# A change to a kernel

A Trainium2 kernel in raw Bass for eight cores. Each change is traced through the code before it is run; then its result is given, and at the end why.

## The inputs

From the reference program:

~~~python
kernel_name = 'mk_prb_d1_jaxref_2048_6a91f2'
def setup_inputs(seed: int = 0):
    np.random.seed(seed)
    _w = jnp.asarray
    def _L0_attn_setup():
        import jax, jax.numpy as jnp
        import numpy as np
        DIM = 2048
        N_HEADS = 32
        N_KV_HEADS = 8
        ROPE_THETA = 10000.0
        def _rope(x, theta):
            B, N, H, D = x.shape
            freq = theta ** (-(jnp.arange(D // 2, dtype=jnp.float32) * (2.0 / D)))
            phase = jnp.arange(N, dtype=jnp.float32)[:, None] * freq[None, :]
            c = jnp.cos(phase)[None, :, None, :]
            s = jnp.sin(phase)[None, :, None, :]
            x0, x1 = (x[..., 0::2], x[..., 1::2])
            return jnp.stack([x0 * c - x1 * s, x0 * s + x1 * c], axis=-1).reshape(B, N, H, D)
        key = jax.random.key(seed)
        k0, k1, k2, k3, k4 = jax.random.split(key, 5)
        B, N = (2, 1024)
        kv_dim = DIM // (N_HEADS // N_KV_HEADS)
        return {'x': jax.random.normal(k0, (B, N, DIM), jnp.float32), 'wq': jax.random.normal(k1, (DIM, DIM), jnp.float32) * 0.02, 'wk': jax.random.normal(k2, (DIM, kv_dim), jnp.float32) * 0.02, 'wv': jax.random.normal(k3, (DIM, kv_dim), jnp.float32) * 0.02, 'wo': jax.random.normal(k4, (DIM, DIM), jnp.float32) * 0.02}
    _L0_attn_in = _L0_attn_setup()
    def _L0_ffn_setup():
        import jax, jax.numpy as jnp
        import numpy as np
        EPS = 1e-05
        def _quant_weight(w):
            scale = jnp.mean(jnp.abs(w)) + EPS
            wq = jnp.clip(jnp.round(w / scale), -1.0, 1.0)
            return (wq, scale)
        def _quant_act(x):
            s = jnp.max(jnp.abs(x), axis=-1, keepdims=True) / 127.0 + EPS
            xq = jnp.clip(jnp.round(x / s), -128.0, 127.0)
            return (xq, s)
        def _qlinear(x, w):
            wq, ws = _quant_weight(w)
            xq, xs = _quant_act(x)
            y = jnp.einsum('bsi,oi->bso', xq, wq)
            return y * xs * ws
        key = jax.random.key(seed)
        k1, k2, k3, k4 = jax.random.split(key, 4)
        H, I = (2048, 8192)
        x = jax.random.normal(k1, (4, 4096, H), dtype=jnp.float32)
        w_gate = jax.random.normal(k2, (I, H), dtype=jnp.float32) * (1.0 / np.sqrt(H))
        w_up = jax.random.normal(k3, (I, H), dtype=jnp.float32) * (1.0 / np.sqrt(H))
        w_down = jax.random.normal(k4, (H, I), dtype=jnp.float32) * (1.0 / np.sqrt(I))
        return {'x': x, 'w_gate': w_gate, 'w_up': w_up, 'w_down': w_down}
    _L0_ffn_in = _L0_ffn_setup()
    _d = {
        "L0_attn_x": _L0_attn_in["x"],
        "L0_attn_wq": _L0_attn_in["wq"],
        "L0_attn_wk": _L0_attn_in["wk"],
        "L0_attn_wv": _L0_attn_in["wv"],
        "L0_attn_wo": _L0_attn_in["wo"],
        "L0_ffn_w_gate": _L0_ffn_in["w_gate"],
        "L0_ffn_w_up": _L0_ffn_in["w_up"],
        "L0_ffn_w_down": _L0_ffn_in["w_down"],
    }
    _x0 = _d["L0_attn_x"]
    _d["L0_attn_x"] = jax.random.normal(jax.random.fold_in(jax.random.key(seed), 1), (8, 2048, 2048), dtype=_x0.dtype)
    del _x0
    return _d
~~~

## The kernel

This version passes the check below. Parts that the changes do not touch are left out, as marked.

~~~python
import numpy as np
import ml_dtypes
import concourse.bass as bass
import concourse.mybir as mybir
from concourse.bass_utils import run_bass_kernel_spmd
F32 = mybir.dt.float32
BF16 = mybir.dt.bfloat16
F16 = mybir.dt.float16
F8 = mybir.dt.float8e4
AF = mybir.ActivationFunctionType
ALU = mybir.AluOpType
AXX = mybir.AxisListType.X
T = 2048
D = 2048
KV = 512
I = 8192
NH = 32
NKV = 8
NT = 16
NP = 4
NU = NT * NP
DC = 16
ICN = 64
MAGIC = float(np.float32(1.5 * 2.0 ** 23))
NEG = -1.0e30
WN = float(2048 * 8192)
_NC_CACHE = {}
def n_max(u):
    return u // NP + 1
# ... lines 30 to 43 stand in the diff
    if t < 0:
        return 2
    u, s = BLK[t]
    nx = n_max(u + 1) if u + 1 < NU else 0
    return min(ST0[min(u + 3, NU)], ST0[u + 1] + -(-(s + 1) * nx // n_max(u)) + 3, NB)
def weighted_count(t):
    if t < 0:
        return 0
    u, s = BLK[t]
    return max(ST0[u] + s - 1 - (1 if s == 2 else 0), 0)
def maxima_of(t):
    return BLK[max_count(t - 1):max_count(t)]
def weighted_of(t):
    return BLK[weighted_count(t - 1):weighted_count(t)]
def last_maxima(t):
    return [v for v, s in maxima_of(t) if s == n_max(v) - 1] if t >= 0 else []
def last_weighted(t):
    return [v for v, s in weighted_of(t) if s == n_max(v) - 1] if t >= 0 else []
def shift_of(t):
    return [v for back in (1, 2) for v in last_maxima(t - back) if min(t - back + 2, ST0[v] - 1) == t]
def key_flip(u):
    i, p = u // NP, u % NP
    return i + 1 < NT and p == (1 if i <= 1 else 2)
def ring_uses():
# ... lines 68 to 86 left out
    for t, (u, s) in enumerate(BLK):
        i, p = u // NP, u % NP
# ... lines 89 to 91 left out
        if s == 0 and u + 3 < NU:
            use("q", u + 3)
        if s == side_step(u) and i + 1 < NT:
# ... lines 95 to 104 left out
        if s == n_max(u) - 1:
            if key_flip(u):
                use("kt", i + 1)
            if u + 3 < NU:
# ... lines 109 to 112 left out
def rope_uses():
    r = {("k", 0): 0, ("q", 0): 1, ("q", 1): 2, ("q", 2): 3}
    for u in range(NU):
        if u + 3 < NU:
            r["q", u + 3] = len(r)
        if u % NP == 1 and u // NP + 1 < NT:
            r["k", u // NP + 1] = len(r)
# ... lines 120 to 123 left out
NS = 64
SWEEPS = ("a1", "b", "a6", "c5", "a7", "c3", "a4")
WFORM = {"a1": 0, "b": 2, "a6": 5, "c5": 4, "a7": 6, "c3": 1, "a4": 3}
XFORM = {"a1": 3, "b": 4, "a6": 1, "c5": 0, "a7": 2, "c3": 5, "a4": 6}
HSWEEPS = ("a1", "d4", "b", "a6", "c5", "a7", "c3")
HFORM = {"d4": 3, "a1": 0, "b": 2, "a6": 5, "c5": 4, "a7": 6, "c3": 7}
DFORM = {"d4": 1, "a1": 0, "b": 2, "a6": 5, "c5": 4, "a7": 6, "c3": 3}
NA = 16
def down_jobs(st):
    return range(-(-max(st - NA - 1, 0) * NS // (NS - NA - 1)), -(-max(st - NA, 0) * NS // (NS - NA - 1)))
def by_scalar(n):
    return n < 32 and n % 5 in (1, 3)
def scalar_rounded(n):
    return sum(by_scalar(m) for m in range(min(n, 31) + 1))
def vector_rounded(n):
    return n + 1 - scalar_rounded(n)
def pieces():
    at = {}
    for st in range(NS):
        if st + 1 < NS:
# ... lines 144 to 151 stand in the diff
    return at
PIECE = pieces()
def build_nc():
    nc = bass.Bass("TRN2", target_bir_lowering=False)
    x_d = nc.dram_tensor("x", [T, D], F32, kind="ExternalInput")
    wq_d = nc.dram_tensor("wq", [D, D], F32, kind="ExternalInput")
    wk_d = nc.dram_tensor("wk", [D, KV], F32, kind="ExternalInput")
    wv_d = nc.dram_tensor("wv", [D, KV], F32, kind="ExternalInput")
    wo_d = nc.dram_tensor("wo", [D, D], F32, kind="ExternalInput")
    wg_d = nc.dram_tensor("wgT", [D, I], F32, kind="ExternalInput")
    wu_d = nc.dram_tensor("wuT", [D, I], F32, kind="ExternalInput")
    wd_d = nc.dram_tensor("wdT", [I, D], F32, kind="ExternalInput")
    cs_d = nc.dram_tensor("cs", [128, NT * 96], F32, kind="ExternalInput")
    mask_d = nc.dram_tensor("mask", [128, 128], BF16, kind="ExternalInput")
    pm_d = nc.dram_tensor("maskT", [128, 128], BF16, kind="ExternalInput")
    bm_d = nc.dram_tensor("maskrow", [128, 512], BF16, kind="ExternalInput")
    id_d = nc.dram_tensor("ident", [128, 128], BF16, kind="ExternalInput")
    idf_d = nc.dram_tensor("identf", [128, 128], F32, kind="ExternalInput")
    y_d = nc.dram_tensor("y", [T, D], F32, kind="ExternalOutput")
    xqT_d = nc.dram_tensor("xqT_s", [128, DC * T], F16, kind="Internal")
# ... lines 172 to 176 left out
    sx_d = nc.dram_tensor("sx_s", [1, T], F32, kind="Internal")
    f_d = nc.dram_tensor("f_s", [1, T], F32, kind="Internal")
    A = nc.alloc_sbuf_tensor
    arena = A("arena", [128, 104192], BF16)
    def at(off, n, dt):
        ap = arena[:, off // 2:off // 2 + n * 4 // 2 if dt == F32 else off // 2 + (n if dt != F8 else n // 2)]
        return ap if dt == BF16 else ap.bitcast(dt)
    wbig = at(0, 32 * 1024, BF16)
    xbuf = at(161792, 2 * D, F32)
    f32a = at(178176, 2 * D, F32)
    csb = at(194560, 2048, BF16)
    atb = at(198656, 2048, BF16)
    stg0 = at(202752, 1024, F32)
    wrow = at(206848, 256, F32)[0:1, :]
    xform = tuple(at(k, 8 * 1024, F16) for k in (145408, 14336, 161792, 65536, 81920, 98304, 114688))
    rmgt = at(30720, 3 * 2 * 1024, F32)
    rm = rmgt[:, 0:2048]
    gt = tuple(rmgt[:, 2048 + 1024 * k:3072 + 1024 * k] for k in (0, 1, 3, 2))
    wslot = tuple(at(k, 7 * 1024, F16) for k in (131072, 0))
    sxb = at(55296, T, F32)
# ... lines 197 to 203 stand in the diff
    wdb = tuple(at(131072 + 8192 * k, 16 * 512, F8) for k in range(3))
    hst = tuple(at(155648 + 4096 * k, 1024, F32) for k in range(5))
    cp = tuple(at(176128 + 4096 * k, 1024, F32) for k in range(4))
    yt = tuple(at(192512 + 2048 * k, 512, F32) for k in range(4))
    fb = at(200704, 1024, F32)
    wq = at(0, 16 * 2048, BF16)
    wk = at(65536, 16 * 512, BF16)
    wv = at(81920, 16 * 512, BF16)
    kt = at(98304, 4 * 2048, BF16)
    vv = at(114688, 16 * 512, BF16)
    xs = at(131072, D, F32)
    xnb = at(139264, D, BF16)
    xqb = at(143360, D, BF16)
    xnT = (at(147456, D, BF16), at(151552, D, BF16))
    xqT = at(155648, D, F16)
    qf = (at(159744, 512, F32), at(161792, 512, F32))
    rot = at(163840, 512, F32)
    qb = (at(165888, 512, BF16), at(166912, 512, BF16))
    qT = (at(167936, 512, BF16), at(168960, 512, BF16), at(169984, 512, BF16), at(193792, 512, BF16))
    pT = tuple(at(171008 + 2048 * k, 1024, BF16) for k in range(4))
# ... lines 224 to 227 left out
    wpg = at(185344, 1024, F32)
    wpu = at(189440, 1024, F32)
# ... lines 230 to 250 left out
    wsums = A("wsums", [128, 384], F32)
    wred = A("wred", [128, 3], F32)
    wsum3 = A("wsum3", [128, 3], F32)
    wscl = A("wscl", [128, 3], F32)
    wsinv = A("wsinv", [128, 3], F32)
    sxwu = A("sxwu", [128, NT], F32)
    rowt = A("rowt", [16, 128], F32)
    hm, sh_all, shinv, fq, shwd = (wsums[:, k * NT:(k + 1) * NT] for k in range(5))
    nmagv = A("nmagv", [128, 1], F32)
    zerov = A("zerov", [128, 1], F32)
    magv = A("magv", [128, 1], F32)
    P = nc.alloc_psum_tensor
    pair = [P("pair%d" % k, [128, 1024], F32) for k in range(4)]
    pO, pL = pair[3][:, 0:512], pair[3][:, 512:1024]
    pA, pB = pair[0][:, 0:512], pair[0][:, 512:1024]
    pH = pair[3]
    S = nc.alloc_semaphore
    v_const, d_const, d_cs = S("v_const"), S("d_const"), S("d_cs")
    d_wk, d_wv, d_wq = S("d_wk"), S("d_wv"), [S("d_wq%d" % p) for p in range(NP)]
    full = [S("full%d" % k) for k in range(3)]
    free = [S("free%d" % k) for k in range(3)]
    d_x, v_var, s_rstd, v_negmr, s_xn = S("d_x"), S("v_var"), S("s_rstd"), S("v_negmr"), S("s_xn")
    v_sx, p_xnb, s_xr, v_xq, d_xqT = S("v_sx"), S("p_xnb"), S("s_xr"), S("v_xq"), S("d_xqT")
# ... lines 274 to 280 stand in the diff
    d_wo = [S("d_wo%d" % k) for k in range(4)]
    d_a = [S("d_a0"), S("d_a1")]
    d_x2 = [S("d_x20"), S("d_x21")]
    t_o, v_o, d_y1 = S("t_o"), S("v_o"), [S("d_y10"), S("d_y11")]
    d_raw = [S("d_raw%d" % k) for k in range(4)]
    v_xf = S("v_xf")
    d_g0, s_g0 = S("d_g0"), S("s_g0")
    d_st, s_pc, v_wj, v_wd, d_wdq = [S("d_st%d" % k) for k in range(3)], S("s_pc"), S("v_wj"), S("v_wd"), S("d_wdq")
    v_wf, t_p, s_cp, v_rd = S("v_wf"), S("t_p"), S("s_cp"), S("v_rd")
    v_gm, p_gm, s_sg, v_h, v_rm = S("v_gm"), S("p_gm"), S("s_sg"), S("v_h"), S("v_rm")
    d_h = [S("d_h%d" % k) for k in range(4)]
    t_rm, v_hm, v_f, t_fT, v_fT, d_fT = S("t_rm"), S("v_hm"), S("v_f"), S("t_fT"), S("v_fT"), S("d_fT")
    d_fb, d_hs, v_hs, v_hf = [S("d_fb0"), S("d_fb1")], [S("d_hs%d" % k) for k in range(5)], S("v_hs"), [S("v_hf%d" % k) for k in range(4)]
    v_hm0, s_hs, p_hm = S("v_hm0"), S("s_hs"), S("p_hm")
    d_wb, t_wb, t_ds, s_dc, v_dr = [S("d_wb%d" % k) for k in range(3)], S("t_wb"), S("t_ds"), S("s_dc"), S("v_dr")
    d_yl, v_y, d_y = [S("d_yl%d" % k) for k in range(4)], S("v_y"), [S("d_yo%d" % k) for k in range(4)]
    oab = (csb, atb)
    qbank = (pair[1][:, 0:512], pair[1][:, 512:1024])
    def pre_src(wt, k):
        return wt.ap().rearrange("(c p) o -> p c o", p=128)[:, k // 8, (k % 8) * 1024:(k % 8) * 1024 + 1024]
    def pre_down(k):
        return wd_d.ap().rearrange("(c p) o -> p c o", p=128)[:, k // 2, (k % 2) * 1024:(k % 2) * 1024 + 1024]
    def w_src(q, k):
        return (wg_d, wu_d)[q % 2].ap().rearrange("(c p) o -> p c o", p=128)[
# ... lines 305 to 333 left out
    def pe(t):
# ... lines 335 to 356 left out
        def queries(u):
            project(("q", u), u // NP, wq, 2048, (u % NP) * 512)
# ... lines 359 to 361 left out
        def causal(key, rows):
            for eo in range(2):
                t.matmul(bank(key, eo), identb[:], rows.unsqueeze(1).broadcast_to([128, 4, 128]), start=True, stop=False)
        def max_scores(u, s):
            i, p = u // NP, u % NP
# ... lines 367 to 385 left out
        def shift_rows(u):
# ... lines 387 to 389 left out
            t.matmul(bank(key), msh[u % 2], identb[:].unsqueeze(1).broadcast_to([128, 4, 128]),
                     start=True, stop=True).then_inc(filled(key))
        def scores(u, s):
            p, j = u % NP, key_block(u, s)
# ... lines 394 to 405 left out
        def weighted(u, s):
            p, j, n = u % NP, key_block(u, s), n_max(u)
# ... lines 408 to 445 left out
        for st, (u, s) in enumerate(BLK):
            i, p, n = u // NP, u % NP, n_max(u)
# ... lines 448 to 450 left out
            for v, b in weighted_of(st):
                if b == 0:
                    wait_read(t, ("v", v // NP))
                weighted(v, b)
            for v, b in maxima_of(st):
                if b == 0:
                    wait_read(t, ("qt", v))
                if b == v // NP:
                    wait_read(t, ("kt", b))
                max_scores(v, b)
            if s == 0 and u + 3 < NU:
# ... lines 462 to 467 left out
            if s == side_step(u) and i + 1 < NT:
# ... lines 469 to 476 left out
            if s == n - 1:
                if key_flip(u):
                    rot_flip(("kt", i + 1), ("k", i + 1))
                if u + 3 < NU:
# ... lines 481 to 485 left out
        t.wait_ge(v_ao, NU)
# ... lines 487 to 504 left out
        for st in range(NS):
            q = st
            A = pair[st % 2]
# ... lines 508 to 510 left out
            def sweep(name, dst, first):
# ... lines 512 to 517 left out
                ins.then_inc(t_p)
# ... lines 519 to 552 left out
            if st == NA:
                t.wait_ge(d_drow, 16)
                t.wait_ge(v_h, 4 * (NA // 2))
# ... lines 556 to 558 left out
            if st == NA:
                t.wait_ge(v_dscl, 1)
        t.wait_ge(v_rd, 3 * NS)
        t.wait_ge(v_h, 2 * NS)
        t.wait_ge(v_rm, NS)
# ... lines 564 to 569 left out
        t.wait_ge(v_fT, 1)
# ... lines 571 to 611 left out
    def dve(v):
# ... lines 613 to 630 left out
        def x_scale(i):
            v.wait_ge(s_xn, i + 1)
            v.reduce_max(xmax[:], xs, axis=AXX, apply_absolute_value=True)
# ... lines 634 to 662 left out
        def max_block(u, s):
            i = u // NP
            key = ("max", u, s)
            wait_full(v, key)
            if s < 4 * (i // 4):
                v.tensor_reduce(mx4[:, :, s % 4, s // 4], both(key).rearrange("p (e t) -> p e t", e=2),
                                AXX, ALU.max).then_inc(read(key))
# ... lines 670 to 672 left out
            v.tensor_reduce(mx3[:, :, slot], blk, AXX, ALU.max).then_inc(read(key))
        def shift_parts(u):
            i = u // NP
# ... lines 676 to 678 left out
            v.tensor_reduce(mfin[:], mx3[:, :, 0:i // 4 + i % 4 + 1], AXX, ALU.max)
# ... lines 680 to 692 left out
        def absum(k):
            v.wait_ge(d_pu, 16 * (k + 1))
            v.reduce_sum(wsums[:, 128 + k:129 + k], wpu, axis=AXX, apply_absolute_value=True).then_inc(v_abs)
# ... lines 696 to 710 left out
        xq_evict(0)
        x_stats(1)
        x_rstd(1)
        x_scale(1)
        x_quant(1)
        k_evict(0)
        q_evict(0)
        q_evict(1)
        q_evict(2)
        for w in range(2):
            max_block(w, 0)
            shift_parts(w)
            shift_evict(w)
        for st, (u, s) in enumerate(BLK):
            i, p, n = u // NP, u % NP, n_max(u)
            for w in last_weighted(st - 1):
                out_scale(w)
            for w, b in maxima_of(st):
                max_block(w, b)
                if b == n_max(w) - 1:
# ... lines 731 to 737 stand in the diff
                    x_evict(i + 1)
                if p == 2:
                    xq_evict(i + 1)
            if s == n - 1:
                if p == 1 and i + 2 < NT:
                    x_rstd(i + 2)
                if p == 2 and i + 2 < NT:
                    x_scale(i + 2)
                if p == 3 and i + 2 < NT:
                    x_quant(i + 2)
                if key_flip(u):
                    k_evict(i + 1)
                if u + 3 < NU:
                    q_evict(u + 3)
            for w in shift_of(st):
                shift_evict(w)
        for w in last_weighted(NB - 1):
            out_scale(w)
        out_scale(NU - 1)
        v.wait_ge(s_abs, 128)
        v.drain()
        for w in range(2):
            v.reduce_sum(wred[:, w:w + 1], wsums[:, w * 128:(w + 1) * 128], axis=AXX)
        v.drain().then_inc(v_wred)
        def shares(q, k):
            lo = wf(q, 2 * k)
            v.wait_ge(s_g0, 2 * k + 2) if q == 0 else v.wait_ge(s_pc, PIECE["w", q, 2 * k + 1] + 1)
# ... lines 765 to 775 left out
        for i in range(NT):
# ... lines 777 to 794 left out
            if i == 3:
                v.wait_ge(t_wsum, 1)
                pHv = pH[:, 0:256].rearrange("p (k t) -> p k t", t=2)
                for w in range(2):
                    v.reduce_sum(wsum3[:, w:w + 1], pHv[:, :, w], axis=AXX)
                v.drain()
                v.tensor_scalar(wscl[:, 0:2], wsum3[:, 0:2], 1.0 / WN, epsv[:], ALU.mult, ALU.add)
                v.drain()
                v.reciprocal(wsinv[:, 0:2], wscl[:, 0:2])
                v.tensor_scalar(sxwu[:], sx_all[:], wscl[:, 1:2], None, ALU.mult).then_inc(v_wscl)
                v.wait_ge(t_sxT, 1)
                v.tensor_copy(rowt[:], pair[2][0:16, 0:128]).then_inc(v_sxT)
            if i == 12:
                combine(0)
        for k in range(4):
            v.wait_ge(d_raw[k], 16)
        v.wait_ge(t_o, 4 * NT)
        v.drain()
        v.tensor_tensor(t2, b22, t1, ALU.subtract).then_inc(v_xf)
        v.tensor_tensor(t3, b22, b12, ALU.subtract).then_inc(v_xf)
        v.drain()
# ... lines 816 to 824 stand in the diff
            v.tensor_tensor(gt[k], src, gt[k], ALU.mult).then_inc(v_h)
        def running_max(b):
            v.drain()
            two = rmgt[:, 2048:6144].rearrange("p (k b t) -> p b t k", k=2, b=2)[:, b]
            half = rm[:, b * 1024:(b + 1) * 1024]
            v.reduce_max(ut[1], two, axis=AXX, apply_absolute_value=True)
            v.drain()
            v.tensor_tensor(half, ut[1], half, ALU.max).then_inc(v_rm)
        def corner(st, k, b, psum, cnt, order):
            n = st // 2
            dst = gt[k] if st % 2 == 0 else ut[k]
            v.wait_ge(t_p, 7 * st + cnt)
            v.wait_ge(s_cp, 3 * st + (1, 2, 3)[k])
            if st % 2 == 0 and n:
                v.wait_ge(d_h[k], 16 * n)
            v.tensor_tensor(dst, psum[:], ut[k], ALU.add).then_inc(v_rd)
            if st % 2:
                hidden(n, k, b, ut[k], order)
                if k == 1:
                    running_max(1)
        def last_corner(st):
            n = st // 2
            A = pair[st % 2]
            v.wait_ge(t_p, 7 * st + 7)
# ... lines 849 to 853 left out
                v.wait_ge(s_sg, 4 * n + 4)
                v.tensor_tensor(gt[3], A[:], gt[3], ALU.mult).then_inc(v_h)
                running_max(0)
        def down_share(j):
            v.wait_ge(s_pc, PIECE["d", j, 1] + 1)
            if j:
                v.wait_ge(d_wdq, 32 * j)
            v.tensor_scalar(wdf[0], wtmp, 1.0, -1.0, ALU.min, ALU.max, saturate=False).then_inc(v_wj)
            v.drain()
            v.tensor_tensor(df(4), df(1), df(0), ALU.subtract, saturate=False)
            v.tensor_tensor(df(6), df(3), df(1), ALU.subtract, saturate=False)
            v.drain()
            v.tensor_tensor(df(5), df(3), df(4), ALU.subtract, saturate=False)
            v.drain()
            v.tensor_tensor(df(1), df(2), df(5), ALU.subtract, saturate=False).then_inc(v_wd)
        for st in range(NS):
            A, B, C = pair[st % 2], pair[2], pair[3]
            if st:
                last_corner(st - 1)
# ... lines 873 to 882 stand in the diff
                shares(st + 1, 0)
                shares(st + 1, 1)
                combine(st + 1)
# ... lines 886 to 893 stand in the diff
                v.reduce_sum(wsum3[:, 2:3], pair[1][:, 0:128], axis=AXX)
                v.drain()
                v.tensor_scalar(wscl[:, 2:3], wsum3[:, 2:3], 1.0 / WN, epsv[:], ALU.mult, ALU.add)
                v.drain()
                v.reciprocal(wsinv[:, 2:3], wscl[:, 2:3]).then_inc(v_dscl)
        last_corner(NS - 1)
        v.wait_ge(t_rm, 1)
        v.reduce_max(hm[:, 0:8], pair[0].ap().rearrange("p (i t) -> p i t", t=128), axis=AXX)
        v.wait_ge(t_rm, 2)
        v.reduce_max(hm[:, 8:16], pair[1].ap().rearrange("p (i t) -> p i t", t=128), axis=AXX)
        v.drain()
        v.tensor_mul(hm[:], hm[:], sxwu[:])
        v.drain()
        v.tensor_scalar(sh_all[:], hm[:], 1.0 / 127.0, epsv[:], ALU.mult, ALU.add)
        v.drain()
        v.reciprocal(shinv[:], sh_all[:])
        v.tensor_scalar(shwd[:], sh_all[:], wscl[:, 2:3], None, ALU.mult)
        v.drain()
        v.tensor_mul(fq[:], shinv[:], sxwu[:]).then_inc(v_f)
        v.wait_ge(t_fT, 1)
        v.tensor_copy(rowt[:], pair[2][0:16, 0:128]).then_inc(v_fT)
        def h_round(g, lo, hi):
            fbg = fb[:, (g % 2) * 512:(g % 2) * 512 + 512]
            for j in range(lo, hi):
# ... lines 918 to 921 left out
                if n < 32:
                    v.wait_ge(d_hs[n % 5], 16 * (n // 5 + 1))
                    v.tensor_tensor(slot, slot, fbg.unsqueeze(1).broadcast_to([128, 2, 512]), ALU.mult).then_inc(v_hm0)
# ... lines 925 to 952 left out
        v.wait_ge(d_fb[0], 16)
# ... lines 954 to 981 left out
    def act(s):
# ... lines 983 to 996 left out
            wait_full(s, key)
            if r >= 2:
                s.wait_ge(p_rope, r - 1)
            s.activation(qf[r % 2], bank(key), AF.Copy, scale=scale).then_inc(read(key))
        def v_evict(i):
            wait_full(s, ("v", i))
            s.activation(vv[:, i * 512:(i + 1) * 512], bank(("v", i)), AF.Copy).then_inc(read(("v", i)))
        def weights(u, k):
            g = ST0[u] + k
            wait_full(s, ("exp", u, k))
            if g >= 4:
                s.wait_ge(t_av, g - 3)
            s.activation(pT[g % 4], both(("exp", u, k)), AF.Exp).then_inc(read(("exp", u, k)))
        def inverse_sum(u):
            s.wait_ge(t_av, ST0[u + 1])
            if u:
                s.wait_ge(v_ao, u)
            s.activation(linv, pL[:], AF.Ln)
            s.drain()
# ... lines 1016 to 1022 stand in the diff
        for i in range(2):
            x_rstd(i)
            x_norm(i)
            x_round(i)
        rot_evict(("k", 0), 1.0)
        rot_evict(("q", 0), 0.125)
        v_evict(0)
        rot_evict(("q", 1), 0.125)
        rot_evict(("q", 2), 0.125)
        for st, (u, b) in enumerate(BLK):
            i, p, n = u // NP, u % NP, n_max(u)
# ... lines 1034 to 1040 stand in the diff
            if b == side_step(u) and i + 1 < NT:
                if p == 1:
                    rot_evict(("k", i + 1), 1.0)
                if p == 3:
                    v_evict(i + 1)
            if b == n // 2 and i + 2 < NT:
                if p == 1:
                    x_rstd(i + 2)
                if p == 2:
                    x_norm(i + 2)
                if p == 3:
                    x_round(i + 2)
        inverse_sum(NU - 1)
        def piece(slot, out, scale, out_in):
            s.activation(slot, slot, AF.Identity, bias=magv[:], scale=scale)
            s.drain()
            return s.activation(out, out_in, AF.Identity, bias=nmagv[:])
        s.wait_ge(v_wscl, 1)
        for j in range(4):
            s.wait_ge(d_g0, 16 * (j + 1))
            piece(stg0, w_out(0, j), wsinv[:, 0:1],
                  stg0.rearrange("p (c e o) -> p c e o", c=4, e=2)).then_inc(s_g0)
        s.preload_act_table(AF.Silu)
        def w_piece(q, k):
            r = PIECE["w", q, k]
            if q >= 2:
                s.wait_ge(t_p, 7 * (q - 1))
            s.wait_ge(d_st[r % 3], 16 * (r // 3 + 1))
            piece(stg[r % 3], w_out(q, k), wsinv[:, q % 2:q % 2 + 1],
                  stg[r % 3].rearrange("p (c e o) -> p c e o", c=4, e=2)).then_inc(s_pc)
# ... lines 1071 to 1077 stand in the diff
                s.wait_ge(v_wj, j)
            else:
                s.wait_ge(v_dscl, 1)
            s.wait_ge(d_st[r % 3], 16 * (r // 3 + 1))
            piece(stg[r % 3], wtmp[:, k * 1024:(k + 1) * 1024], wsinv[:, 2:3], stg[r % 3]).then_inc(s_pc)
        def keep(st, k, psum, cnt):
            n = st // 2
            s.wait_ge(t_p, 7 * st + cnt)
            if st % 2:
                s.wait_ge(v_rd, 3 * (st - 1) + (1, 3, 2)[k])
            elif n and k == 1:
                s.wait_ge(v_rm, 2 * n)
            elif n:
                s.wait_ge(v_h, 4 * (n - 1) + (1, 3, 2)[k])
            s.activation(ut[k], psum[:], AF.Copy).then_inc(s_cp)
        def silu(n, k, order):
            s.wait_ge(v_gm, n + 1) if k == 3 else s.wait_ge(p_gm, 3 * n + order)
            s.activation(gt[k], gt[k], AF.Silu, scale=wscl[:, 0:1]).then_inc(s_sg)
        for st in range(NS):
            A, n = pair[st % 2], st // 2
            if st + 1 < NS:
                w_piece(st + 1, 0)
                w_piece(st + 1, 1)
            keep(st, 0, A, 1)
            if st + 1 < NS:
                w_piece(st + 1, 2)
                w_piece(st + 1, 3)
            keep(st, 1, A, 3)
            if st % 2:
                silu(n, 2, 2)
# ... lines 1108 to 1122 stand in the diff
                d_piece(j, 0)
                d_piece(j, 1)
            if st % 2 == 0:
                silu(n, 0, 1)
        def y_load(n):
            ti, col = tile_of(n)
            if n >= 4:
                s.wait_ge(d_y[n % 4], 16 * (n // 4))
            s.dma_start(yt[n % 4], y_d.ap()[ti * 128:(ti + 1) * 128, col:col + 512]).then_inc(d_yl[n % 4], 16)
        def y_store(n):
            ti, col = tile_of(n)
            s.wait_ge(v_y, n + 1)
            s.dma_start(y_d.ap()[ti * 128:(ti + 1) * 128, col:col + 512], yt[n % 4]).then_inc(d_y[n % 4], 16)
        def tile_of(n):
            r, blk, e = n // 8, n % 8 // 2, n % 2
            th, dh = ((0, 0), (1, 1), (1, 0), (0, 1))[blk]
            return 4 * (r // 2) + 2 * th + e, (r % 2) * 1024 + 512 * dh
        def hold(r, k, psum, cnt):
            s.wait_ge(t_ds, 7 * r + cnt)
            if r:
                s.wait_ge(v_y, 8 * (r - 1) + 2 * (0, 3, 1, 2)[k] + 2)
            s.activation(cp[k], psum[:], AF.Copy).then_inc(s_dc)
        s.wait_ge(v_rd, 3 * NS)
        s.wait_ge(v_h, 2 * NS)
# ... lines 1147 to 1176 left out
    def sp(y):
        def x_load(i):
            if i:
                y.wait_ge(v_xq, i)
            y.dma_start(xs, x_d.ap()[i * 128:(i + 1) * 128, :]).then_inc(d_x, 16)
        def xq_store(i):
            wait_read(y, ("xq", i, 0))
            wait_read(y, ("xq", i, 1))
            y.dma_start(xqT_d.ap().rearrange("p (c t) -> p c t", t=T)[:, :, i * 128:(i + 1) * 128],
                        xqT.rearrange("p (c t) -> p c t", t=128)).then_inc(d_xqT, 16)
        def a_store(u):
            y.wait_ge(v_ao, u + 1)
            y.dma_start(aT_d.ap()[:, u * 512:(u + 1) * 512], ao[u % 2]).then_inc(d_aT[u % 2], 16)
        x_load(0)
        y.dma_start(identb[:], id_d.ap()).then_inc(d_const, 16)
        y.dma_start(identf[:], idf_d.ap()).then_inc(d_const, 16)
        y.dma_start(mkeys, mask_d.ap()).then_inc(d_const, 16)
        y.dma_start(mqueries, pm_d.ap()).then_inc(d_const, 16)
        y.dma_start(bmask, bm_d.ap()).then_inc(d_const, 16)
        y.dma_start(cs, cs_d.ap()).then_inc(d_cs, 16)
        x_load(1)
        xq_store(0)
        for u in range(NU):
# ... lines 1200 to 1212 stand in the diff
                xq_store(i + 1)
        a_store(NU - 2)
        a_store(NU - 1)
# ... lines 1216 to 1222 stand in the diff
            if i >= 2:
                y.wait_ge(t_o, 4 * (i - 1))
            y.dma_start(oab[sl], aT_d.ap()[:, i * D:(i + 1) * D]).then_inc(d_a[sl], 16)
            if i >= 2:
                y.wait_ge(v_o, 4 * (i - 1))
            y.dma_start(xbuf[:, sl * D:(sl + 1) * D], x_d.ap()[i * 128:(i + 1) * 128, :]).then_inc(d_x2[sl], 16)
        def raw_load(k, c0, t0):
            y.dma_start(xform[3 + k].rearrange("p (c t) -> p c t", t=1024),
                        xqT_d.ap().rearrange("p (c t) -> p c t", t=T)[:, c0:c0 + 8, t0:t0 + 1024]
                        ).then_inc(d_raw[k], 16)
        o_load(0)
        for i in range(NT):
            if i + 1 < NT:
                o_load(i + 1)
            if i:
                y.wait_ge(v_o, 4 * i)
                y.dma_start(y_d.ap()[(i - 1) * 128:i * 128, :],
                            f32a[:, ((i - 1) % 2) * 2048:((i - 1) % 2 + 1) * 2048]).then_inc(d_y1[(i - 1) % 2], 16)
            if i == 0:
                y.wait_ge(v_wred, 1)
# ... lines 1243 to 1245 left out
            if i == 4:
                y.wait_ge(v_sxT, 1)
                y.dma_start(sx_d.ap().rearrange("o (p t) -> (o p) t", t=128), rowt[:]).then_inc(d_sxT, 16)
            if 4 <= i < 8:
                raw_load(i - 4, *((0, 0), (8, 0), (8, 1024), (0, 1024))[i - 4])
                if i > 4:
                    y.wait_ge(s_g0, i - 4)
                y.dma_start(stg0.rearrange("p (c o) -> p c o", c=4), w_src(0, i - 4)).then_inc(d_g0, 16)
        y.wait_ge(v_o, 4 * NT)
        y.dma_start(y_d.ap()[(NT - 1) * 128:NT * 128, :], f32a[:, 2048:4096]).then_inc(d_y1[1], 16)
        def stage_load(key, src):
            r = PIECE[key]
            if r >= 3:
                y.wait_ge(s_pc, r - 2)
            dst = stg[r % 3].rearrange("p (c o) -> p c o", c=4) if key[0] == "w" else stg[r % 3]
            y.dma_start(dst, src).then_inc(d_st[r % 3], 16)
        y.wait_ge(d_sxT, 16)
        y.dma_start(sxb, sx_d.ap().broadcast_to([128, T])).then_inc(d_sxb, 16)
        y.wait_ge(d_y1[0], 128)
        y.wait_ge(d_y1[1], 128)
        y.wait_ge(s_g0, 4)
        for st in range(NS):
            if st + 1 < NS:
# ... lines 1269 to 1276 stand in the diff
                y.wait_ge(d_dred, 16)
                y.dma_start(wrow[:, 0:128], partd_d.ap()).then_inc(d_drow, 16)
# ... lines 1279 to 1289 stand in the diff
                m = n - 3
                if m % 2 == 0:
                    y.wait_ge(t_wb, m // 2 + 1)
                else:
# ... lines 1294 to 1304 stand in the diff
            weight_load(n)
    def pool(g):
        def x_cast(i):
            g.wait_ge(s_xn, i + 1)
            if i:
                wait_full(g, ("xt", i - 1, 1))
            g.tensor_copy(xnb, xs).then_inc(p_xnb)
        def rope(key):
            r = ROPE[key]
            kind, i = key[0], key[1] // NP if key[0] == "q" else key[1]
            src, dst = qf[r % 2], qb[r % 2]
            wait_read(g, key)
            if r >= 2:
                old = ROPE_KEY[r - 2]
                wait_full(g, ("qt" if old[0] == "q" else "kt", old[1]))
            sv, rv, dv = (a.rearrange("p (h q f) -> p h q f", h=8, q=2) for a in (src, rot, dst))
            g.tensor_mul(rot.rearrange("p (h f) -> p h f", h=8), src.rearrange("p (h f) -> p h f", h=8),
                         cs[:, i * 96 + 32:i * 96 + 96].unsqueeze(1).broadcast_to([128, 8, 64]))
            g.tensor_mul(src.rearrange("p (h f) -> p h f", h=16), src.rearrange("p (h f) -> p h f", h=16),
                         cs[:, i * 96:i * 96 + 32].unsqueeze(1).broadcast_to([128, 16, 32]))
# ... lines 1325 to 1332 left out
        for p in range(NP):
# ... lines 1334 to 1344 left out
        for u in range(NU):
            i, p = u // NP, u % NP
            if u + 3 < NU:
                rope(("q", u + 3))
            if p == 1 and i + 1 < NT:
                rope(("k", i + 1))
            if p == 2 and i + 2 < NT:
                x_cast(i + 2)
        for og in range(4):
            g.dma_start(wbig.rearrange("p (c o) -> p c o", o=2048)[:, :, og * 512:(og + 1) * 512],
                        wo_d.ap().rearrange("(c p) o -> p c o", p=128)[:, :, og * 512:(og + 1) * 512]
                        ).then_inc(d_wo[og], 16)
        def h_store(n, k, order):
            a, b = ((0, 0), (0, 1), (1, 1), (1, 0))[k]
            g.wait_ge(v_h, 4 * n + order)
            g.dma_start(h_d.ap().rearrange("p (c t) -> p c t", t=T)[:, 2 * n + a, b * 1024:(b + 1) * 1024],
                        gt[k]).then_inc(d_h[k], 16)
        def forms_store(j):
            c, dp = j // 2, j % 2
            g.wait_ge(v_wd, j + 1)
            to = wdq_d.ap().rearrange("p (q f c o) -> p q f c o", q=2, f=7, c=32)[:, dp, :, c, :]
            g.dma_start(to[:, 0:4], wdf[0].rearrange("p (f o) -> p f o", f=4)).then_inc(d_wdq, 16)
            g.dma_start(to[:, 4:7], wdf[1].rearrange("p (f o) -> p f o", f=3)).then_inc(d_wdq, 16)
# ... lines 1368 to 1379 stand in the diff
            if st % 2 == 0:
                if n:
                    h_store(n - 1, 3, 4)
                gate_scale(st, 0, 0, 1)
            else:
# ... lines 1385 to 1392 stand in the diff
            else:
                h_store(n, 2, 2)
# ... lines 1395 to 1402 stand in the diff
            if n >= 5 and by_scalar(n - 5):
                g.wait_ge(s_hs, scalar_rounded(n - 5))
            elif n >= 5:
                g.wait_ge(v_hs, vector_rounded(n - 5))
            c0 = 2 * j
            g.dma_start(hst[n % 5].rearrange("p (c t) -> p c t", c=2),
                        h_d.ap().rearrange("p (c t) -> p c t", t=T)[:, c0:c0 + 2, 512 * gr:512 * gr + 512]
                        ).then_inc(d_hs[n % 5], 16)
        for k in range(4):
            g.wait_ge(d_h[k], 16 * 32)
        g.wait_ge(v_rm, NS)
        for n in range(3):
            h_load(n)
        for n in range(128):
            gr = n // 32
            if n + 3 < 128:
                h_load(n + 3)
            if n % 32 == 0:
                g.wait_ge(d_fb[gr % 2], 16 * (gr // 2 + 1))
# ... lines 1422 to 1424 left out
            fbg = fb[:, (gr % 2) * 512:(gr % 2) * 512 + 512]
            g.wait_ge(d_hs[n % 5], 16 * (n // 5 + 1))
            g.tensor_tensor(slot, slot, fbg.unsqueeze(1).broadcast_to([128, 2, 512]), ALU.mult).then_inc(p_hm)
# ... lines 1428 to 1435 left out
def _host_constants():
# ... lines 1437 to 1440 left out
    cs = np.concatenate([cv, sv, -sv], axis=1).astype(np.float32)
# ... lines 1442 to 1450 left out
    heads = [(2 * p + eo) * 4 + hh for p in range(NP) for hh in range(4) for eo in range(2)]
# ... lines 1452 to 1455 left out
def kernel(L0_attn_x, L0_attn_wq, L0_attn_wk, L0_attn_wv, L0_attn_wo,
# ... lines 1457 to 1474 left out
    return np.stack([np.asarray(r["y"], np.float32) for r in res.results], axis=0)
~~~

## The check

Each version is built for the chip and then run in the instruction-level simulator with its race detector on. The run must end, and the outputs must be finite and agree with the reference within bounds. A version can fail by a data race, a semaphore race, a deadlock, NaN or inf, wrong values, a read of memory that it has not written, or a refusal by the build. The simulator fills memory that was never written with NaN and refuses most reads of bytes that still belong to an earlier tile. The race detector takes semaphore waits and drains, with what follows from them, as order. Queue order serves between TensorE's matmuls and transposes, except in the row-tile case below; on another engine it does not order a compute instruction's write after an earlier compute instruction's read, whatever the distance. It also counts as data races, when nothing orders them, two engines on one PSUM bank and 32-partition quadrant, reads included; two matmuls from different row tiles of one tiling mode into one bank and quadrant; and two Pool instructions in which different Q7 cores both read or both write the same 16 partitions, the cores being counted from each operand's start partition. A wait on an engine's compute instruction covers its earlier compute instructions. Most reads of SBUF or PSUM bytes last written under another tensor's name are refused, padding included.

## Change 1, to the kernel above

~~~diff
--- before.py
+++ after.py
@@ -30,14 +30,19 @@
 def key_block(u, s):
     return u // NP if s == 0 else s - 1
 ST0 = [sum(n_max(v) for v in range(u)) for u in range(NU + 1)]
-PRE_N = [0] + [2] * 13 + [3] * 2
-PRE0 = [sum(PRE_N[v // NP] for v in range(u)) for u in range(NU + 1)]
+UP_N = [0] + [2] * 13 + [3] * 2
+GD_N = [0, 2] + [3] * 14
+UP0 = [sum(UP_N[v // NP] for v in range(u)) for u in range(NU + 1)]
+GD0 = [sum(GD_N[v // NP] for v in range(u)) for u in range(NU + 1)]
 def side_step(u):
     return min(n_max(u) - 1, max(1, n_max(u) // 2))
-def pre_at(u, s):
-    side = (0, 2, 0, 1)[u % NP]
-    n = PRE_N[u // NP]
-    return (n - min(side, n) if s == 0 else 0) + (min(side, n) if s == side_step(u) else 0)
+def up_pieces(u, s):
+    at = (side_step(u), n_max(u) - 1, 0) if u % NP == 1 else (0, side_step(u), n_max(u) - 1)
+    at = sorted(at[:UP_N[u // NP]])
+    return [UP0[u] + k for k in range(UP_N[u // NP]) if at[k] == s]
+def gate_pieces(u, s):
+    at = (0, side_step(u), n_max(u) - 1)
+    return [GD0[u] + k for k in range(GD_N[u // NP]) if at[k] == s]
 BLK = [(u, s) for u in range(NU) for s in range(n_max(u))]
 NB = len(BLK)
 def max_count(t):
@@ -144,8 +149,8 @@
             for k in range(4):
                 at["w", st + 1, k] = len(at)
         if st < NA:
-            for k in range(6):
-                at["a", 6 * st + k] = len(at)
+            for k in range(5):
+                at["a", 5 * st + k] = len(at)
         for j in down_jobs(st):
             for k in range(2):
                 at["d", j, k] = len(at)
@@ -197,7 +202,6 @@
     ut = tuple(at(178176 + 4096 * k, 1024, F32) for k in range(3))
     stg = tuple(at(190464 + 4096 * k, 1024, F32) for k in range(3))
     wtmp = at(202752, 2048, F16)
-    wpre = at(202752, 1024, F32)
     wdf = (at(63488, 4 * 512, F8), at(206848, 3 * 512, F8))
     hform = tuple(at(16384 * k, 32 * 256, F16) for k in range(8))
     hraw = at(0, 4 * 32 * 256, F16)
@@ -274,7 +278,6 @@
     p_rope, v_msh, t_av, s_linv, v_ao, d_aT = (
         S("p_rope"), S("v_msh"), S("t_av"), S("s_linv"), S("v_ao"), [S("d_aT0"), S("d_aT1")])
     d_pg, d_pu, s_abs, v_abs = S("d_pg"), S("d_pu"), S("s_abs"), S("v_abs")
-    d_ab, v_ab = S("d_ab"), S("v_ab")
     v_wred, d_wred, d_wrow, t_wsum, v_wscl = S("v_wred"), S("d_wred"), S("d_wrow"), S("t_wsum"), S("v_wscl")
     v_dred, d_dred, d_drow, t_dsum, v_dscl = S("v_dred"), S("d_dred"), S("d_drow"), S("t_dsum"), S("v_dscl")
     t_sxT, v_sxT, d_sxT, d_sxb = S("t_sxT"), S("v_sxT"), S("d_sxT"), S("d_sxb")
@@ -731,7 +734,7 @@
                     shift_parts(w)
             if s == 0 and p == 1 and i + 2 < NT:
                 x_stats(i + 2)
-            for k in range(PRE0[u] + sum(pre_at(u, b) for b in range(s)), PRE0[u] + sum(pre_at(u, b) for b in range(s + 1))):
+            for k in up_pieces(u, s):
                 absum(k)
             if s == side_step(u) and i + 1 < NT:
                 if p == 0:
@@ -816,9 +819,6 @@
         v.tensor_tensor(b12, b21, t2, ALU.subtract).then_inc(v_xf)
         v.memset(rm, 0.0)
         v.wait_ge(d_sxb, 16)
-        def absum_down(k):
-            v.wait_ge(d_ab, 16 * (k + 1))
-            v.reduce_sum(wsums[:, 352 + k:353 + k], wpre, axis=AXX, apply_absolute_value=True).then_inc(v_ab)
         def hidden(n, k, b, src, order):
             v.wait_ge(s_sg, 4 * n + order)
             v.drain()
@@ -873,10 +873,8 @@
             corner(st, 0, 0, B, 2, 1)
             for j in down_jobs(st - 1)[1:]:
                 down_share(j)
-            if st < NA:
-                absum_down(2 * st)
             if st == NA:
-                v.wait_ge(s_pc, PIECE["a", 95] + 1)
+                v.wait_ge(s_pc, PIECE["a", 79] + 1)
                 v.drain()
                 v.reduce_sum(wred[:, 2:3], wsums[:, 256:384], axis=AXX).then_inc(v_dred)
             if st + 1 < NS:
@@ -886,8 +884,6 @@
             corner(st, 2, 1, A, 5, 2)
             for j in down_jobs(st)[:1]:
                 down_share(j)
-            if st < NA:
-                absum_down(2 * st + 1)
             corner(st, 1, 1, C, 6, 3)
             if st == NA:
                 v.wait_ge(t_dsum, 1)
@@ -1016,7 +1012,8 @@
             s.activation(linv, linv, AF.Exp, scale=-1.0).then_inc(s_linv)
         def absum(k):
             s.wait_ge(d_pg, 16 * (k + 1))
-            s.activation(wpg, wpg, AF.Abs, accum_out=wsums[:, k:k + 1]).then_inc(s_abs)
+            col = k if k < 128 else 128 + k
+            s.activation(wpg, wpg, AF.Abs, accum_out=wsums[:, col:col + 1]).then_inc(s_abs)
         s.add_instruction(mybir.InstLoadActFuncSet(
             name=s.bass.get_next_instruction_name(), act_func_set_id=6, ins=[], outs=[]))
         s.wait_ge(v_const, 1)
@@ -1034,7 +1031,7 @@
             weights(u, b)
             for w in last_weighted(st):
                 inverse_sum(w)
-            for k in range(PRE0[u] + sum(pre_at(u, c) for c in range(b)), PRE0[u] + sum(pre_at(u, c) for c in range(b + 1))):
+            for k in gate_pieces(u, b):
                 absum(k)
             if b == 0 and u + 3 < NU:
                 rot_evict(("q", u + 3), 0.125)
@@ -1071,7 +1068,7 @@
         def absum_down(k):
             r = PIECE["a", k]
             s.wait_ge(d_st[r % 3], 16 * (r // 3 + 1))
-            s.activation(stg[r % 3], stg[r % 3], AF.Abs, accum_out=wsums[:, 256 + k:257 + k]).then_inc(s_pc)
+            s.activation(stg[r % 3], stg[r % 3], AF.Abs, accum_out=wsums[:, 304 + k:305 + k]).then_inc(s_pc)
         def d_piece(j, k):
             r = PIECE["d", j, k]
             if j:
@@ -1108,15 +1105,15 @@
                 silu(n, 1, 3)
             if st < NA:
                 for k in range(3):
-                    absum_down(6 * st + k)
+                    absum_down(5 * st + k)
             for j in down_jobs(st)[:1]:
                 d_piece(j, 0)
             keep(st, 2, pair[3], 4)
             if st % 2:
                 silu(n, 3, 4)
             if st < NA:
-                for k in range(3, 6):
-                    absum_down(6 * st + k)
+                for k in range(3, 5):
+                    absum_down(5 * st + k)
             for j in down_jobs(st)[:1]:
                 d_piece(j, 1)
             for j in down_jobs(st)[1:]:
@@ -1200,13 +1197,17 @@
             i, p = u // NP, u % NP
             if p == 0 and i + 2 < NT:
                 x_load(i + 2)
-            for k in range(PRE0[u], PRE0[u + 1]):
-                if k:
-                    y.wait_ge(s_abs, k)
-                y.dma_start(wpg, pre_src(wg_d, k)).then_inc(d_pg, 16)
-                if k:
-                    y.wait_ge(v_abs, k)
-                y.dma_start(wpu, pre_src(wu_d, k)).then_inc(d_pu, 16)
+            for c in range(3):
+                k = GD0[u] + c
+                if k < GD0[u + 1]:
+                    if k:
+                        y.wait_ge(s_abs, k)
+                    y.dma_start(wpg, pre_src(wg_d, k) if k < 128 else pre_down(k - 128)).then_inc(d_pg, 16)
+                k = UP0[u] + c
+                if k < UP0[u + 1]:
+                    if k:
+                        y.wait_ge(v_abs, k)
+                    y.dma_start(wpu, pre_src(wu_d, k)).then_inc(d_pu, 16)
             if u >= 2:
                 a_store(u - 2)
             if p == 2 and i + 1 < NT:
@@ -1216,7 +1217,7 @@
         y.wait_ge(d_aT[0], 8 * NU)
         y.wait_ge(d_aT[1], 8 * NU)
         y.wait_ge(d_xqT, 16 * NT)
-        y.wait_ge(s_abs, 128)
+        y.wait_ge(s_abs, 176)
         y.wait_ge(v_abs, 128)
         def o_load(i):
             sl = i % 2
@@ -1269,8 +1270,8 @@
                 for k in range(4):
                     stage_load(("w", st + 1, k), w_src(st + 1, k))
             if st < NA:
-                for k in range(6 * st, 6 * st + 6):
-                    stage_load(("a", k), pre_down(k))
+                for k in range(5 * st, 5 * st + 5):
+                    stage_load(("a", k), pre_down(48 + k))
             if st == NA:
                 y.wait_ge(v_dred, 1)
                 y.dma_start(partd_d.ap().rearrange("o (p t) -> (o p) t", t=1), wred[:, 2:3]).then_inc(d_dred, 16)
@@ -1279,11 +1280,6 @@
             for j in down_jobs(st):
                 for k in range(2):
                     stage_load(("d", j, k), d_src(j, k))
-        y.wait_ge(v_fT, 1)
-        y.dma_start(f_d.ap().rearrange("o (p t) -> (o p) t", t=128), rowt[:]).then_inc(d_fT, 16)
-        def factor_load(g):
-            y.dma_start(fb[:, (g % 2) * 512:(g % 2) * 512 + 512],
-                        f_d.ap()[:, 512 * g:512 * g + 512].broadcast_to([128, 512])).then_inc(d_fb[g % 2], 16)
         def weight_load(n):
             r, k, half = n // 14, n % 14 // 2, n % 2
             if n >= 3:
@@ -1294,11 +1290,18 @@
                     y.wait_ge(t_ds, m // 2 + 1)
             off = ((r % 2) * 7 + DFORM[HSWEEPS[k]]) * 16384 + half * 8192
             y.dma_start(wdb[n % 3], wdq_d.ap()[:, off:off + 8192]).then_inc(d_wb[n % 3], 16)
+        y.wait_ge(d_wdq, 32 * NS)
+        y.wait_ge(t_p, 7 * NS)
+        weight_load(0)
+        y.wait_ge(v_fT, 1)
+        y.dma_start(f_d.ap().rearrange("o (p t) -> (o p) t", t=128), rowt[:]).then_inc(d_fT, 16)
+        def factor_load(g):
+            y.dma_start(fb[:, (g % 2) * 512:(g % 2) * 512 + 512],
+                        f_d.ap()[:, 512 * g:512 * g + 512].broadcast_to([128, 512])).then_inc(d_fb[g % 2], 16)
         y.wait_ge(d_fT, 16)
         factor_load(0)
         factor_load(1)
-        y.wait_ge(d_wdq, 32 * NS)
-        for n in range(112):
+        for n in range(1, 112):
             if n in (28, 56):
                 y.wait_ge(v_hs, vector_rounded(n // 28 * 32 - 1))
                 factor_load(n // 28 + 1)
@@ -1368,12 +1371,6 @@
         def gate_scale(st, k, b, order):
             g.wait_ge(v_rd, 3 * st + order)
             g.tensor_tensor(gt[k], gt[k], sxb[:, b * 1024:(b + 1) * 1024], ALU.mult).then_inc(p_gm)
-        def pre_load(k):
-            if k:
-                g.wait_ge(v_ab, k)
-            g.dma_start(wpre, pre_down(96 + k)).then_inc(d_ab, 16)
-        g.wait_ge(s_g0, 4)
-        pre_load(0)
         g.wait_ge(d_sxb, 16)
         for st in range(NS):
             n = st // 2
@@ -1385,8 +1382,6 @@
                 h_store(n, 0, 1)
             for j in down_jobs(st - 1)[1:]:
                 forms_store(j)
-            if st < NA:
-                pre_load(2 * st + 1)
             if st % 2 == 0:
                 gate_scale(st, 2, 1, 2)
                 gate_scale(st, 1, 1, 3)
@@ -1395,8 +1390,6 @@
                 h_store(n, 1, 3)
             for j in down_jobs(st)[:1]:
                 forms_store(j)
-            if st + 1 < NA:
-                pre_load(2 * st + 2)
         h_store(NS // 2 - 1, 3, 4)
         def h_load(n):
             gr, j = n // 32, n % 32
~~~

### Trace

1. Hunks in order.
 - Tables: `PRE_N`/`PRE0`/`pre_at` give way to `UP_N`, `GD_N`, `UP0`, `GD0`, `up_pieces`, `gate_pieces`.
 - `pieces()`: five "a" pieces per `st` instead of six.
 - SBUF names and semaphores: `wpre`, `d_ab`, `v_ab` go.
 - DVE: `absum` follows `up_pieces`; its `absum_down` goes; the `st == NA` wait names `PIECE["a", 79]`.
 - ACT: `absum` takes k to 175 with `col = 128 + k` from 128 up; `absum_down` writes from column 304; three plus two calls per `st`.
 - SP: gate and up loads interleaved by c; phase wait `s_abs` 176; stage loads take `pre_down(48 + k)`; `weight_load(0)` moves ahead of the `v_fT` wait, with a new `t_p` wait.
 - Pool: `pre_load` and `g.wait_ge(s_g0, 4)` go.

2. Counts. `UP_N`: 13 rows of 2 times 4 is 104, two rows of 3 times 4 is 24, total 128. `GD_N`: 2·4 = 8, 14·3·4 = 168, total 176, that is 128 gate pieces plus 48 down pieces. Staged pieces: 16·5 = 80. Down blocks are `pre_down(0..47)` then `pre_down(48..127)`: all 128 once. Columns: gate 0..127, up 128..255, down 256..303 and 304..383. `wsums` has 384 columns, and `wred[:, 2:3]` sums 256:384. Every column has one writer among these pieces.

3. Does each piece fall on exactly one step? Row i=1 has n=2, side=min(1,1)=1. Gate steps are (0,1). Up steps are (0,1), and for p=1 (1,1), so both come at s=1 in order k. Row 2 has n=3, side=1: gate (0,1,2); up (0,1), p=1 (1,2). Row 15 has n=16, side=8: gate (0,8,15), up sorted to the same triple for every p. Row 0 yields none. All steps are below n and nondecreasing, so consumer order equals load order.

4. Buffer reuse. SP loads `wpg` after `s_abs` ≥ k, so ACT has finished piece k-1; ACT waits `d_pg` 16·(k+1), which only load k can complete. `wpu` works likewise with `v_abs`. One load is in flight per semaphore, so no wait can be met by another load's increments.

5. Can SP's interleaving form a cycle? Take unit 5 (i=1, p=1). SP issues gate c0, up c0, then gate c1 after ACT's absum at (5,0), then up c1 after DVE's first absum at (5,1). DVE's second absum at (5,1) waits for that up c1, which hangs on the first and stands behind gate c1. ACT at (5,1) needs gate c1, issued before up c1. No circle.

6. Middle case, unit 9 (i=2, p=1, n=3). ACT at (9,2) wants gate c2. SP reaches it after up c1, which waits for DVE's absum at (9,1). ACT has by then completed the exp for (9,2) and everything before. DVE at (9,1) wants `last_weighted(st - 1)` inverses, done by ACT one step earlier, and maxima of units at most u+2, whose `qt` comes from `rot_evict` calls of earlier units. ACT's absum at b stands ahead of the `rot_evict` of the same step, but absum (u,0) waits only on units before u and absum (u,side) on ACT (u,0) and DVE up to (u-1,n-1). DVE's `q_evict(u+2)` at (u-1,n-1) uses an ACT eviction at (u-1,0).

7. Other SP work in that loop. `a_store(u-2)` follows unit u's loads, the last of which wait for side-step absums. `out_scale(u-1)` runs in about step (u,2) and reuses the `ao` buffer of u-3, whose store SP issues in iteration u-1, after side-step absums of u-1. DVE is past these. `x_load(i+2)` waits `v_xq` i+2, reached by `x_quant(i+1)` at the end of row i-1; `xq_store(i+1)` waits on `xq_evict` at p=2 side step. Both lie ahead of the (u,0) absum they delay. The last unit, 63, ends with gate piece 175 at (63,15) and has no load after it. The ring bodies are left out, but their uses follow the printed step order, and the change adds none.

8. End of attention. DVE's `s_abs` 128 by itself now covers only 128 of ACT's 176 pieces. Is that read too early? `wred[:, 0:2]` reads columns 0..255 only; ACT's other 48 pieces write 256 and up, disjoint. Reuse of `wpg` (185344..189440) by `f32a` follows SP's `s_abs` 176, because `o_load` supplies `d_a` and `d_x2` only after it, and the `t_o` matmuls need `aT` data.

9. `v_dred`: columns 256..303 come from ACT's earlier `absum`, 304..383 from `absum_down`. DVE waits `s_pc` past piece a79; a wait on ACT's instruction covers its earlier ones. `v.drain()` stays, although DVE itself writes none of these columns now.

10. Staging ring. For `st` < 16 SP's order is four w and five a, as in `pieces()`. ACT goes w0, w1, w2, w3, a0..a2, a3, a4; `down_jobs` is empty until `st`=17 (`range(0, 2)`). Indices agree, and `r % 3` reuse waits `s_pc` r-2.

11. Removed Pool waits. `s_g0` guarded 202752, where `wpre` overlaid `stg0`. The next writer there is ACT's `d_piece(0, 0)` into `wtmp`, after `v_dscl`; DVE reached that after `shares(0, k)` waited `s_g0` to 4. So ACT's late read of `stg0` is ordered before ACT's new write by the return through DVE. Pool's remaining instructions carry their own `v_rd`, `v_h`, `v_wd` waits.

12. Early `weight_load(0)`. It writes `wdb[0]`, 131072..139264, inside `wslot[0]` (131072..145408). Does a matmul, ACT piece or `combine` still use it? `y.wait_ge(t_p, 7 * NS)` is 448, the total that `last_corner(63)` also uses, so every sweep has read its weights, and the forms were made before being read. `hform` ends at 131072, `rm` is at 30720, `hst` starts at 155648: no neighbour enters. The DRAM source is complete at `d_wdq` 2048 = 64·2·16, the total of all `forms_store` increments. Pool needs nothing from SP beyond the stage loads already issued, so this cannot hang. Loads 1 and 2, which cross `xform[0]` at 145408, remain behind `v_fT`. `weight_load` is defined above its first call, and `range(1, 112)` keeps the counts for `d_wb`.

13. Operands: ACT Abs with an accumulator into one fp32 column keeps its form; `pre_down` gives a [128,1024] block like `pre_src`. The Trainium skill states that cheap functions such as abs appear in every activation table set, so the extra pieces cause no missing function.

14. Weighing: the riskiest access is the early write to `wdb[0]`, closed by `y.wait_ge(t_p, 7 * NS)`. The remaining doubt is a wait cycle through the left-out ring code, for which nothing printed gives an edge. The forecast is a pass.

Verdict before the run: it passes the check (chance of passing: 85 in 100).

### Result

The version passed the check. It also gave the right result on a Trainium2 chip.

## Why change 1 passed

A near version deadlocked:

~~~text
DeadlockException: Deadlock detected!
simulate(): machine quiescent with 5 timeline(s) still parked — deadlock:
  Core 0: DVE waits for SP, SP waits for DVE.
  Core 0: DVE is stuck at I-27278 (EventSemaphore, just before kernel.py:697): d_pu (Sem133) is 1728 and must be >= 1760. SP I-38040 (DMACopy, kernel.py:1209) would add 16, but comes 1 instruction after I-38039, where SP is stuck; 19 more instructions would add to it.
  Core 0: SP is stuck at I-38039 (EventSemaphore, just before kernel.py:1209): v_abs (Sem135) is 107 and must be >= 108. DVE I-27279 (TensorReduce, kernel.py:697) would add 1, but comes 1 instruction after I-27278, where DVE is stuck; 20 more instructions would add to it.
[cut]
~~~

From that version to this one:

~~~diff
--- before.py
+++ after.py
@@ -39,4 +39,5 @@
 def up_pieces(u, s):
     at = (side_step(u), n_max(u) - 1, 0) if u % NP == 1 else (0, side_step(u), n_max(u) - 1)
+    at = sorted(at[:UP_N[u // NP]])
     return [UP0[u] + k for k in range(UP_N[u // NP]) if at[k] == s]
 def gate_pieces(u, s):
~~~

The place that could most easily have broken is the order in which DVE asks for its up pieces. `wpu` is one buffer: SP loads piece k only after `y.wait_ge(v_abs, k)`, and DVE sums it after `v.wait_ge(d_pu, 16 * (k + 1))`. This code gives the rule that decides the case: the steps at which DVE takes pieces must never fall as k grows, because SP cannot load a later piece before the earlier one is summed. `at = sorted(at[:UP_N[u // NP]])` ensures it.

Without that line a unit with p = 1 in the two rows with `UP_N` 3 has `at = (side_step(u), n_max(u) - 1, 0)`, so its third piece comes at s = 0. The first such unit is 57, with `UP0` 104 + 3 = 107 and steps (7, 14, 0). At (57, 0) DVE asks for piece 109, so `d_pu` must reach 16·110 = 1760. Pieces 0 to 107 are loaded, which is 1728. SP wants `v_abs` 108 before it loads piece 108, but piece 107 is unsummed, so `v_abs` stays 107. These are the message's numbers, and each engine waits for the other. Sorted, the steps are (0, 7, 14). Units with two pieces, p = 1 included, were already in order.

The trace in hindsight. The forecast was right. Step 3 decided it: it ran rows 1, 2 and 15, found that the up steps are "sorted to the same triple for every p", and concluded that "consumer order equals load order". Step 4 added the `wpu` handshake. Step 14 ranked the early `wdb[0]` write as riskiest, while the near run broke at the order that step 3 closed. One statement does not hold as written: step 7 says that unit 63 ends with gate piece 175 and "has no load after it", but in the c = 2 pass SP loads up piece 127 after gate piece 175. That load waits only for `v_abs` 127, which DVE's sum of piece 126 at (63, 8) supplies, so the forecast is unaffected. Step 7 rested partly on left-out ring bodies, and step 11 on a `shares(0, k)` call that is not printed. The passing run settles step 14's doubt about a wait cycle in the simulator, and the chip run gave the right result.

To carry over. When work pieces that share one buffer are spread anew over loop steps, list the step of each piece for every case of the table, the longest rows included, and check that the consumer takes them in the order in which the loader's wait on the previous piece allows.
